# Final combine and layer-norm tail rebuilt in groups of four token tiles, with all eight PSUM banks and the normalise step on ScalarE

A Trainium2 kernel in raw Bass, reviewed for correctness before it was run.

## The reference

~~~python
import numpy as np
import jax
import jax.numpy as jnp
def _softmax(x, axis=-1):
    return jax.nn.softmax(x, axis=axis)
def _gelu(x):
    return jax.nn.gelu(x, approximate=True)
def _silu(x):
    return jax.nn.silu(x)
def _sigmoid(x):
    return jax.nn.sigmoid(x)
def _layernorm(x, axis=-1, eps=1e-05):
    m = jnp.mean(x, axis=axis, keepdims=True)
    v = jnp.var(x, axis=axis, keepdims=True)
    return (x - m) / jnp.sqrt(v + eps)
def _scatter_add(tgt, idx, src, axis=0):
    return tgt.at[idx].add(src)
def _segment_sum(src, seg, n):
    return jax.ops.segment_sum(src, seg, n)
kernel_name = 'mk_seq_postln_d1_jaxref_r4_1978d0'
def setup_inputs(seed: int=0):
    np.random.seed(seed)
    _w = jnp.asarray
    def _L0_attn_setup():
        import jax, jax.numpy as jnp
        import numpy as np
        import math
        B, S, DM, H = (4, 1024, 256, 16)
        HD = DM // H
        key = jax.random.key(seed)
        ks = jax.random.split(key, 5)
        def xavier(k, shape):
            bound = math.sqrt(6.0 / (shape[0] + shape[1]))
            return jax.random.uniform(k, shape, jnp.float32, -bound, bound)
        return {'x': jax.random.normal(ks[0], (B, S, DM), jnp.float32), 'Wq': xavier(ks[1], (DM, DM)), 'Wk': xavier(ks[2], (DM, DM)), 'Wv': xavier(ks[3], (DM, DM)), 'Wfc': xavier(ks[4], (DM, DM))}
    _L0_attn_in = _L0_attn_setup()
    def _L0_ffn_setup():
        import jax, jax.numpy as jnp
        import numpy as np
        from jax import lax
        B, S, H = (2, 256, 256)
        I = 128
        E = 32
        TOP_K = 4
        N_GROUP = 4
        TOPK_GROUP = 2
        SCALE = 2.5
        N_SHARED = 2
        SH_I = I * N_SHARED
        def _route(tokens, router_weight, router_bias):
            logits = tokens.astype(jnp.float32) @ router_weight.astype(jnp.float32).T
            scores = jax.nn.sigmoid(logits)
            sfc = scores + router_bias[None, :]
            T = tokens.shape[0]
            grp = sfc.reshape(T, N_GROUP, E // N_GROUP)
            group_scores = lax.top_k(grp, 2)[0].sum(-1)
            _, gidx = lax.top_k(group_scores, TOPK_GROUP)
            gmask = jax.nn.one_hot(gidx, N_GROUP, dtype=sfc.dtype).sum(1)
            smask = jnp.broadcast_to(gmask[:, :, None], (T, N_GROUP, E // N_GROUP)).reshape(T, E)
            tmp = jnp.where(smask > 0, sfc, 0.0)
            _, topk_idx = lax.top_k(tmp, TOP_K)
            topk_w = jnp.take_along_axis(scores, topk_idx, axis=1)
            topk_w = topk_w / (topk_w.sum(-1, keepdims=True) + 1e-20)
            topk_w = topk_w * SCALE
            return (topk_idx, topk_w)
        key = jax.random.key(seed)
        ks = jax.random.split(key, 10)
        std = 0.02
        return {'hidden_states': jax.random.normal(ks[0], (B, S, H), jnp.float32), 'router_weight': jax.random.normal(ks[1], (E, H), jnp.float32) * std, 'router_bias': jnp.zeros((E,), jnp.float32), 'gate_w': jax.random.normal(ks[2], (E, I, H), jnp.float32) * std, 'up_w': jax.random.normal(ks[3], (E, I, H), jnp.float32) * std, 'down_w': jax.random.normal(ks[4], (E, H, I), jnp.float32) * std, 'shared_gate_w': jax.random.normal(ks[5], (SH_I, H), jnp.float32) * std, 'shared_up_w': jax.random.normal(ks[6], (SH_I, H), jnp.float32) * std, 'shared_down_w': jax.random.normal(ks[7], (H, SH_I), jnp.float32) * std}
    _L0_ffn_in = _L0_ffn_setup()
    _d = {'L0_attn_x': _L0_attn_in['x'], 'L0_attn_Wq': _L0_attn_in['Wq'], 'L0_attn_Wk': _L0_attn_in['Wk'], 'L0_attn_Wv': _L0_attn_in['Wv'], 'L0_attn_Wfc': _L0_attn_in['Wfc'], 'L0_ffn_router_weight': _L0_ffn_in['router_weight'], 'L0_ffn_router_bias': _L0_ffn_in['router_bias'], 'L0_ffn_gate_w': _L0_ffn_in['gate_w'], 'L0_ffn_up_w': _L0_ffn_in['up_w'], 'L0_ffn_down_w': _L0_ffn_in['down_w'], 'L0_ffn_shared_gate_w': _L0_ffn_in['shared_gate_w'], 'L0_ffn_shared_up_w': _L0_ffn_in['shared_up_w'], 'L0_ffn_shared_down_w': _L0_ffn_in['shared_down_w']}
    _x0 = _d['L0_attn_x']
    _d['L0_attn_x'] = jax.random.normal(jax.random.fold_in(jax.random.key(seed), 1), (4, 1024, 256), dtype=_x0.dtype)
    del _x0
    return _d
def reference(L0_attn_x, L0_attn_Wq, L0_attn_Wk, L0_attn_Wv, L0_attn_Wfc, L0_ffn_router_weight, L0_ffn_router_bias, L0_ffn_gate_w, L0_ffn_up_w, L0_ffn_down_w, L0_ffn_shared_gate_w, L0_ffn_shared_up_w, L0_ffn_shared_down_w):
    def _L0_attn_ref(x, Wq, Wk, Wv, Wfc):
        import jax, jax.numpy as jnp
        import numpy as np
        import math
        B, S, DM, H = (4, 1024, 256, 16)
        HD = DM // H
        b, s, dm = x.shape
        h, hd = (H, dm // H)
        Q = (x @ Wq.T).reshape(b, s, h, hd)
        K = (x @ Wk.T).reshape(b, s, h, hd)
        V = (x @ Wv.T).reshape(b, s, h, hd)
        scores = jnp.einsum('bshd,bstd->bsht', Q, K) / math.sqrt(hd)
        attn = jax.nn.softmax(scores, axis=-1)
        out = jnp.einsum('bsht,bstd->bshd', attn, V).reshape(b, s, dm)
        return out @ Wfc.T
    def _L0_ffn_ref(hidden_states, router_weight, router_bias, gate_w, up_w, down_w, shared_gate_w, shared_up_w, shared_down_w):
        import jax, jax.numpy as jnp
        import numpy as np
        from jax import lax
        B, S, H = (2, 256, 256)
        I = 128
        E = 32
        TOP_K = 4
        N_GROUP = 4
        TOPK_GROUP = 2
        SCALE = 2.5
        N_SHARED = 2
        SH_I = I * N_SHARED
        def _route(tokens, router_weight, router_bias):
            logits = tokens.astype(jnp.float32) @ router_weight.astype(jnp.float32).T
            scores = jax.nn.sigmoid(logits)
            sfc = scores + router_bias[None, :]
            T = tokens.shape[0]
            grp = sfc.reshape(T, N_GROUP, E // N_GROUP)
            group_scores = lax.top_k(grp, 2)[0].sum(-1)
            _, gidx = lax.top_k(group_scores, TOPK_GROUP)
            gmask = jax.nn.one_hot(gidx, N_GROUP, dtype=sfc.dtype).sum(1)
            smask = jnp.broadcast_to(gmask[:, :, None], (T, N_GROUP, E // N_GROUP)).reshape(T, E)
            tmp = jnp.where(smask > 0, sfc, 0.0)
            _, topk_idx = lax.top_k(tmp, TOP_K)
            topk_w = jnp.take_along_axis(scores, topk_idx, axis=1)
            topk_w = topk_w / (topk_w.sum(-1, keepdims=True) + 1e-20)
            topk_w = topk_w * SCALE
            return (topk_idx, topk_w)
        tokens = hidden_states.reshape(-1, H)
        topk_idx, topk_w = _route(tokens, router_weight, router_bias)
        gate_vals = jax.nn.silu(jnp.einsum('th,eih->tei', tokens, gate_w))
        up_vals = jnp.einsum('th,eih->tei', tokens, up_w)
        hidden_vals = gate_vals * up_vals
        expert_out = jnp.einsum('tei,ehi->teh', hidden_vals, down_w)
        sel = jnp.take_along_axis(expert_out, topk_idx[:, :, None], axis=1)
        mixed = (sel * topk_w[:, :, None].astype(sel.dtype)).sum(1)
        mixed = mixed.reshape(hidden_states.shape)
        sg = jax.nn.silu(jnp.einsum('bsh,ih->bsi', hidden_states, shared_gate_w))
        su = jnp.einsum('bsh,ih->bsi', hidden_states, shared_up_w)
        shared = jnp.einsum('bsi,hi->bsh', sg * su, shared_down_w)
        return mixed + shared
    x = L0_attn_x
    x = _layernorm(x + _L0_attn_ref(x, L0_attn_Wq, L0_attn_Wk, L0_attn_Wv, L0_attn_Wfc), axis=-1)
    x = _layernorm(x + _L0_ffn_ref(x, L0_ffn_router_weight, L0_ffn_router_bias, L0_ffn_gate_w, L0_ffn_up_w, L0_ffn_down_w, L0_ffn_shared_gate_w, L0_ffn_shared_up_w, L0_ffn_shared_down_w), axis=-1)
    return x
_drawn_inputs = setup_inputs
def setup_inputs(seed=0):
    import zlib
    import numpy as np
    out = dict(_drawn_inputs(seed))
    spreads = {'L0_ffn_router_bias': (0.0, 0.51)}
    factors = {'L0_ffn_router_weight': 4.564,
     'L0_ffn_gate_w': 3.824,
     'L0_ffn_up_w': 3.778,
     'L0_ffn_down_w': 3.778,
     'L0_ffn_shared_gate_w': 3.405,
     'L0_ffn_shared_up_w': 3.363,
     'L0_ffn_shared_down_w': 3.368}
    for name, (base, spread) in spreads.items():
        noise = np.random.default_rng([zlib.crc32(name.encode()), seed]).standard_normal(out[name].shape)
        drawn = base * np.exp(spread * noise) if base else spread * noise
        out[name] = jnp.asarray(drawn.astype(out[name].dtype))
    for name, factor in factors.items():
        out[name] = (out[name] * factor).astype(out[name].dtype)
    return out
~~~

## The kernel before

This version passed the check below.

Parts that the change does not touch are left out, as marked.

~~~python
from contextlib import ExitStack
import concourse.bass as bass
from concourse import mybir
F32 = mybir.dt.float32
BF16 = mybir.dt.bfloat16
U32 = mybir.dt.uint32
I32 = mybir.dt.int32
ALU = mybir.AluOpType
ACT = mybir.ActivationFunctionType
AX = mybir.AxisListType.X
P = 128
NTOK, DM = 4096, 256
NT = NTOK // P
KC = DM // P
NH = 16
HD = DM // NH
NE, EI = 32, 128
TOPK, NGROUP = 4, 4
GSZ = NE // NGROUP
SHI = 256
SCALE = 2.5
EPS = 1e-5
CT = 512
CH = NTOK // CT
TPC = CT // P
SLOT = 8
GRP = CT // SLOT
QB, KB = 2, 4
HALF = 2
SUP = GRP // 4 // HALF
ROW = DM + 8
ID, WT = DM, DM + 1
FILL_ACT, FILL_SP = 10, 20
QUAD = 4
MAXTILES = NTOK * TOPK // P + NE - 1
EBITS = 5
assert NE == 1 << EBITS
SLOTS = 2 * P
PADS = SLOTS + SLOTS // QUAD
REGION = NTOK + P
XROWS = NE * REGION + QUAD * P
NOWHERE = 1 << 18
assert MAXTILES + QUAD <= SLOTS
class Tile:
    def __init__(self, pair, par, ways=2):
        self.pair, self.par, self.ways, self.n = pair, par, ways, pair * ways + par
    def ago(self, k):
        q = self.par - k
        return Tile(self.pair + q // self.ways, q % self.ways, self.ways)
    @property
    def exists(self):
        return not isinstance(self.n, int) or 0 <= self.n < NT
    def since(self, k):
        return not isinstance(self.n, int) or self.n >= k
def each_step(eng, first, last, lead, lag, body, ways=2, unroll=2):
    size = ways * unroll
    lo = -(-(lag + ways) // size) * size
    hi = (NT - lead) // size * size
    for s in range(first, lo):
        body(Tile(s // ways, s % ways, ways))
    with eng.Fori(lo // size, hi // size) as block:
        for s in range(size):
            body(Tile(block * unroll + s // ways, s % ways, ways))
    for s in range(hi, last + 1):
        body(Tile(s // ways, s % ways, ways))
def chunk(n):
    return 0 <= n < CH
def build(nc, xT, x, wqkv, wfc, wr, rbias, wsgu, wsd, wgu, wd, out):
    xs = nc.dram_tensor("expert_rows", [XROWS, ROW], F32).ap()
    z = nc.dram_tensor("pick_rows", [TOPK * NTOK, DM], F32).ap()
    q_slots = nc.dram_tensor("q_slots", [CH, SLOT, DM, GRP], F32).ap()
    k_slots = nc.dram_tensor("k_slots", [CH, SLOT, DM, GRP], F32).ap()
    v_slots = nc.dram_tensor("v_slots", [CH, SLOT, DM, GRP], F32).ap()
    o_slots = nc.dram_tensor("o_slots", [CH, SLOT, DM, GRP], F32).ap()
    with ExitStack() as ctx:
        def sb(name, shape, dt=F32):
            return ctx.enter_context(nc.sbuf_tensor(name, shape, dt))
        def bank(name):
            return ctx.enter_context(nc.psum_tensor(name, [P, 512], F32))
        def sem(name):
            return ctx.enter_context(nc.semaphore(name))
        def over(tensor, at, *shape):
            size = 1
            for n in shape:
                size *= n
            part = tensor[:, at:at + size]
            if len(shape) == 2:
                return part.rearrange("p (a b) -> p a b", a=shape[0])
            if len(shape) == 3:
                return part.rearrange("p (a b c) -> p a b c", a=shape[0], b=shape[1])
            return part
        wqkv_sb = sb("wqkv_sb", [P, KC, 3 * DM])
        wfc_sb = sb("wfc_sb", [P, KC, DM])
# ... lines 94 to 118 left out
        PT = over(wgu_sb, 14336, HALF, 512)
        O_sb = over(wgu_sb, 15360, HD * GRP)
        xT_sb = [over(wd_sb, i * 1024, KC, CT) for i in range(2)]
        QT = over(wd_sb, 2048, KC, CT)
        KT = over(wd_sb, 3072, KC, CT)
        VT = over(wd_sb, 4096, KC, CT)
        OT = [over(wd_sb, 5120 + i * 1024, KC, CT) for i in range(2)]
        WD_EARLY, GU_EARLY = 5120 // DM, 6144 // (KC * 2 * EI)
# ... lines 127 to 138 left out
        rstdt = sb("rstdt", [P, TPC])
        sx = sb("sx", [P, NT * DM])
        stage = sb("stage", [P, TPC, TOPK, ROW])
        eneg = sb("eneg", [P, TPC * NE])
# ... lines 143 to 151 left out
        best = sb("best", [P, TPC, 8])
        bidx = sb("bidx", [P, TPC, 8], U32)
        onehot = sb("onehot", [P, TPC, TOPK, NE], BF16)
        wsel = sb("wsel", [P, TPC, TOPK, NE])
        w4 = sb("w4", [P, TPC, TOPK])
        wsum = sb("wsum", [P, TPC])
        wsum1 = sb("wsum1", [P, TPC])
        wrec = sb("wrec", [P, TPC])
        idw = sb("idw", [P, TPC, TOPK, 2])
        ranks_sb = sb("ranks_sb", [P, TPC + 1, NE])
        rank = sb("rank", [P, TPC, TOPK])
        pos = sb("pos", [P, TPC, TOPK], U32)
        mv = [sb(f"mv{i}", [P, 2]) for i in range(4)]
        veps = [sb(f"veps{i}", [P, 1]) for i in range(4)]
        rstd = [sb(f"rstd{i}", [P, 1]) for i in range(4)]
        cnt_u = sb("cnt_u", [P, NE], U32)
        ntile_u = sb("ntile_u", [P, NE], U32)
        ntile = sb("ntile", [P, NE])
        tend = sb("tend", [P, NE])
        ones_e = sb("ones_e", [P, NE])
        past = sb("past", [P, 2, NE])
        pend = sb("pend", [P, 2, NE])
        slot_e = sb("slot_e", [P, 2])
        slot_first = sb("slot_first", [P, 2])
        slot_k = sb("slot_k", [P, 2])
        slot_row = sb("slot_row", [P, 4])
        region0 = sb("region0", [P, NE])
        tab = sb("tab", [1, PADS + NE + 8], I32)
        pack = [sb(f"pack{i}", [1, SLOTS // QUAD]) for i in range(2)]
        packed = sb("packed", [1, SLOTS // QUAD], U32)
        before = sb("before", [1, SLOTS // QUAD], U32)
        quadf = sb("quadf", [P, 1], U32)
        ids = [sb(f"ids{i}", [P, 2], U32) for i in range(2)]
        meta = [sb(f"meta{i}", [P, 2, 2]) for i in range(2)]
        xtT = [over(prod, i * 2 * DM, 2 * KC * P) for i in range(2)]
        chT = over(prod, 4 * DM, 2 * P)
        y_sb = [over(prod, (5 + 2 * i) * DM, 2, DM) for i in range(2)]
        xt = [over(prod, 9 * DM + i * 2 * ROW, 2, ROW) for i in range(2)]
        cth = [over(prod, 9 * DM + 4 * ROW + i * 2 * EI, 2, EI) for i in range(2)]
        cgth = over(prod, 9 * DM + 4 * ROW + 4 * EI, 2, EI)
        ch = over(prod, 9 * DM + 4 * ROW + 6 * EI, 2, EI)
        DWAYS = 4
        zt = [over(wgu_sb, i * TOPK * DM, TOPK, DM) for i in range(DWAYS)]
        z2 = [over(wgu_sb, (DWAYS * TOPK + i * 2) * DM, 2, DM) for i in range(DWAYS)]
        o2 = [over(wgu_sb, (DWAYS * (TOPK + 2) + i) * DM, DM) for i in range(DWAYS)]
        banks = [bank(f"bank{i}") for i in range(8)]
        tr_ps = banks[3]
        SEMS = """xT_loaded0 xT_loaded1 x_loaded0 x_loaded1 qkv_w small_w big_w consts pads cast zeros bits masks
        q_wr k_wr v_wr o_wr q_rd k_rd v_rd o_rd
        proj_ready evac s_ready smax qk_shift exp_ready p_sum p_rec p_norm pT ptx_ready o_ready o_copied
        y_ready res_ready st mvs veps_ready rstd_ready x1_ready
        x1T_ps x1T_copied logits_ready eneg_ready gu_ready th_ready gth_ready hs_ready sd_ready sx_ready
        route onehot_ready idw_ready staged rank_ready rk pos_ready scat0 scat1 scat2 scat3
        b tabT tab_ready filled_act filled_sp filled_pool
        xt0 xt1 cX_ps cX_copied cmeta ids_ready cgu_ps cth_ready cgth_ready ch_ready chT_ps chT_copied cy_ps cy_copied
        yscat0 yscat1
        z_loaded0 z_loaded1 z_loaded2 z_loaded3 d_a d_ps dst_ready dmv_ready dveps_ready drstd_ready o2_ready
        stored0 stored1 stored2 stored3""".split()
        S = {name: sem(name) for name in SEMS}
        xT_loaded = [S["xT_loaded0"], S["xT_loaded1"]]
        x_loaded = [S["x_loaded0"], S["x_loaded1"]]
        scattered = [S[f"scat{i}"] for i in range(TPC)]
        xt_loaded = [S["xt0"], S["xt1"]]
        y_scattered = [S["yscat0"], S["yscat1"]]
        z_loaded = [S[f"z_loaded{i}"] for i in range(4)]
        stored = [S[f"stored{i}"] for i in range(4)]
        NSMALL = 5 * 16
        NCONST = 13
        NBIG = 5
        QUADS = PADS + NE
        block = ctx.enter_context(nc.Block())
        def wait_apart(eng, semaphore, value):
            goal = value if isinstance(value, int) else eng.snap(eng.to_reg(value))
            eng.wait_ge(S["consts"], NCONST)
            eng.wait_ge(semaphore, goal)
        def n_quads(eng):
            eng.wait_ge(S["tab_ready"], 1)
            return eng.value_load(tab[0:1, QUADS:QUADS + 1], min_val=NTOK * TOPK // P // QUAD - 2,
                                  max_val=(MAXTILES + QUAD - 1) // QUAD - 2) + 2
        def fill_padding(eng, first, last, filled):
            with eng.Fori(first, last) as e:
                row = eng.value_load(tab[0:1, bass.ds(e + PADS, 1)], min_val=0, max_val=XROWS - P)
                eng.dma_start(xs[bass.ds(row, P), :], pad_rows[:, :]).then_inc(filled, 16)
        def slot_rows(dram, n):
            return dram[n].rearrange("t r g -> r t g")
        @block.sync
        def _(sp):
            def load_xT(n):
# ... lines 240 to 289 left out
            for s in range(CH + 2):
# ... lines 291 to 306 left out
                elif s == CH:
                    sp.wait_ge(S["v_wr"], 32 * CH)
                    sp.wait_ge(S["proj_ready"], 6 * CH)
                    sp.dma_start(wd_sb[:, 0:WD_EARLY * DM], wd[:, 0:WD_EARLY * DM]).then_inc(S["big_w"], 16)
                    sp.wait_ge(S["s_ready"], 2 * CH)
                    width = GU_EARLY * KC * 2 * EI
                    sp.dma_start(wgu_sb[:, 0:width], wgu[:, 0:width]).then_inc(S["big_w"], 16)
                if chunk(q):
                    write_o(q)
                if chunk(p):
                    read_v(p)
                if chunk(q):
                    read_o(q)
            sp.wait_ge(S["o_ready"], 2 * CH)
            sp.wait_ge(S["o_rd"], 32 * CH)
            half = (GU_EARLY + 10) * KC * 2 * EI
            sp.dma_start(wgu_sb[:, width:half], wgu[:, width:half]).then_inc(S["big_w"], 16)
            sp.dma_start(wgu_sb[:, half:], wgu[:, half:]).then_inc(S["big_w"], 16)
            sp.wait_ge(S["y_ready"], 2 * CH)
            sp.dma_start(wd_sb[:, WD_EARLY * DM:NE * DM], wd[:, WD_EARLY * DM:NE * DM])\
                .then_inc(S["big_w"], 16)
            quads = n_quads(sp)
            fill_padding(sp, FILL_ACT, FILL_SP, S["filled_sp"])
            for i in range(TPC):
                sp.wait_ge(scattered[i], 16 * TOPK * CH)
            sp.wait_ge(S["filled_act"], 16 * FILL_ACT)
            sp.wait_ge(S["filled_sp"], 16 * (FILL_SP - FILL_ACT))
            sp.wait_ge(S["filled_pool"], 16 * (NE - FILL_SP))
            sp.wait_ge(S["pads"], 16 * QUAD)
            def load_rows(pair, par, first):
                if not first:
                    sp.wait_ge(S["cX_ps"], 2 * pair + par - 1)
                    sp.wait_ge(S["cmeta"], 2 * pair + par - 1)
                for j in range(2):
                    row = sp.value_load(tab[0:1, bass.ds(pair * QUAD + 2 * par + j, 1)],
                                        min_val=0, max_val=XROWS - P)
                    sp.dma_start(xt[par][:, j, :], xs[bass.ds(row, P), :]).then_inc(xt_loaded[par], 16)
            load_rows(0, 0, True)
            load_rows(0, 1, True)
            with sp.Fori(1, quads) as quad:
                load_rows(quad, 0, False)
                load_rows(quad, 1, False)
            for par in range(2):
                sp.wait_ge(y_scattered[par], quads * 32)
            def load_z(t):
                if t.since(DWAYS):
                    sp.wait_ge(S["d_a"], t.n - (DWAYS - 1))
                sp.dma_start(zt[t.par][:, :, :],
                             z.rearrange("(n k) c -> n k c", k=TOPK)[bass.ds(t.n * P, P), :, :])\
                    .then_inc(z_loaded[t.par], 16)
            each_step(sp, 0, NT - 1, 0, 0, load_z, DWAYS, 1)
        @block.gpsimd
        def _(pool):
            pool.memset(V2, 0.0).then_inc(S["zeros"], 1)
            pool.memset(Q2, 0.0).then_inc(S["zeros"], 1)
            pool.memset(ident[:, :], 1.0).then_inc(S["consts"], 1)
            pool.memset(before_b[:, :], 1.0).then_inc(S["consts"], 1)
            pool.memset(ones_b[:, :], 1.0).then_inc(S["consts"], 1)
            pool.memset(neg_half[:, :], -0.5).then_inc(S["consts"], 1)
            pool.memset(pad_rows[:, :], 0.0).then_inc(S["consts"], 1)
            pool.iota(iota_e[:, :], [[1, NE]], base=0, channel_multiplier=0,
                      allow_small_or_imprecise_dtypes=True).then_inc(S["consts"], 1)
            pool.iota(slot_col[:, :], [[P, 2]], base=0, channel_multiplier=1,
# ... lines 370 to 377 left out
            pool.wait_ge(S["consts"], 9)
            pool.affine_select(out=ident[:, :], in_=ident[:, :], compare_op=ALU.is_equal, fill=0.0,
                               base=0, pattern=[[-1, P]], channel_multiplier=1).then_inc(S["consts"], 1)
            pool.affine_select(out=before_b[:, :], in_=before_b[:, :], compare_op=ALU.is_gt, fill=0.0,
# ... lines 382 to 387 left out
            def invert(b):
                pool.wait_ge(S["veps_ready"], b + 1)
                pool.tensor_tensor(rstdt[:, :], vepst[:, :], neg_half[:, :], ALU.pow).then_inc(S["rstd_ready"], 1)
            def expand(p, hf):
                pool.wait_ge(S["pT"], 2 * p + hf + 1)
                if p:
                    pool.wait_ge(S["o_ready"], 2 * p - 1 + hf)
                for t2 in range(QB):
                    pool.tensor_scalar(PTx[:, hf, :, t2 * NH:(t2 + 1) * NH],
                                       PT[:, hf, :].rearrange("p (i m) -> p i m", m=NH),
                                       t2_mask[:, t2:t2 + 1], None, ALU.mult).then_inc(S["ptx_ready"], 1)
            def scatter_rows(e):
                pool.wait_ge(S["pos_ready"], e + 1)
                for i in range(TPC):
                    pool.wait_ge(S["staged"], TPC * e + i + 1)
                    for k in range(TOPK):
                        pool.indirect_dma_start(
                            xs, bass.IndirectOffsetOnAxis(ap=pos[:, i, k:k + 1], axis=0),
                            stage[:, i, k, :], None, bounds_check=XROWS - 1,
                            oob_is_err=False).then_inc(scattered[i], 16)
            for s in range(CH + 4):
                p, b, e = s - 1, s - 3, s - 4
                if chunk(p):
                    for hf in range(HALF):
                        expand(p, hf)
                if chunk(b):
                    invert(b)
                if chunk(e):
                    scatter_rows(e)
            quads = n_quads(pool)
            fill_padding(pool, FILL_SP, NE, S["filled_pool"])
            def scatter_y(pair, par):
                wait_apart(pool, S["ids_ready"], pair * 2 + par + 1)
                wait_apart(pool, S["cy_copied"], pair * 2 + par + 1)
                for j in range(2):
                    pool.indirect_dma_start(
                        z, bass.IndirectOffsetOnAxis(ap=ids[par][:, j:j + 1], axis=0),
                        y_sb[par][:, j, :], None, bounds_check=TOPK * NTOK - 1,
                        oob_is_err=False).then_inc(y_scattered[par], 16)
            with pool.Fori(0, quads) as quad:
                scatter_y(quad, 0)
                scatter_y(quad, 1)
            with pool.Fori(0, NT // DWAYS) as group:
                for par in range(DWAYS):
                    pool.wait_ge(S["dveps_ready"], group * DWAYS + (par + 1))
                    pool.tensor_tensor(rstd[par][:, :], veps[par][:, :], neg_half[:, 0:1], ALU.pow)\
                        .then_inc(S["drstd_ready"], 1)
        def quads_with_ends(eng, quads, body):
            body(0, 0, False, True)
            body(0, 1, True, True)
            with eng.Fori(1, quads - 1) as quad:
                body(quad, 0, True, True)
                body(quad, 1, True, True)
            body(quads - 1, 0, True, True)
            body(quads - 1, 1, True, False)
        @block.scalar
        def _(act):
            act.wait_ge(S["consts"], NCONST)
            for i in range(QUAD):
                act.dma_start(xs[NE * REGION + i * P:NE * REGION + (i + 1) * P, :], pad_rows[:, :])\
                    .then_inc(S["pads"], 16)
            def exponents(p):
                for hf in range(HALF):
                    act.wait_ge(S["qk_shift"], 2 * p + hf + 1)
                    act.activation(expd[:, hf, :], soft[:, hf, :], ACT.Exp, scale=HD ** -0.5)\
                        .then_inc(S["exp_ready"], 1)
            def stage_rows(e):
# ... lines 455 to 489 left out
            def shared_inputs(b):
# ... lines 491 to 496 left out
                if b:
                    act.wait_ge(S["onehot_ready"], b)
                act.activation(eneg[:, :], banks[6][:, 0:TPC * NE], ACT.Exp, scale=-1.0).then_inc(S["eneg_ready"], 1)
                for f in range(2):
                    act.wait_ge(S["gu_ready"], 2 * b + f + 1)
                    if b:
                        act.wait_ge(S["hs_ready"], 2 * b - 1 + f)
                    act.activation(th[:, f, :], banks[2 * f][:, :], ACT.Tanh, scale=0.5).then_inc(S["th_ready"], 1)
            for s in range(CH + 4):
                a, p, q, b, e = s, s - 1, s - 2, s - 3, s - 4
# ... lines 507 to 519 left out
            def copy_xT(n, par):
                act.wait_ge(S["cX_ps"], n + 1)
                if not (isinstance(n, int) and n < 2):
                    act.wait_ge(S["cgu_ps"], n - 1)
                act.activation(xtT[par][:, :], banks[2][:, :], ACT.Copy).then_inc(S["cX_copied"], 1)
            def copy_y(n, par, old):
                act.wait_ge(S["cy_ps"], n + 1)
                if old is not None:
                    act.wait_ge(y_scattered[par], old)
                act.activation(y_sb[par][:, :, :], banks[6 + par][:, :], ACT.Copy)\
                    .then_inc(S["cy_copied"], 1)
            def pairs(quad, par, has_prev, has_next):
                n = quad * 2 + par
                if has_next:
                    copy_xT(n + 1, 1 - par)
                act.wait_ge(S["cgu_ps"], n + 1)
                act.activation(cth[par][:, :, :],
                               banks[par][:, :].rearrange("p (j f) -> p j f", j=2)[:, :, 0:EI],
                               ACT.Tanh, scale=0.5).then_inc(S["cth_ready"], 1)
                if has_prev:
                    first = isinstance(n, int) and n < 3
                    copy_y(n - 1, 1 - par, None if first else (quad * 32 if par else quad * 32 - 32))
            copy_xT(0, 0)
            quads_with_ends(act, quads, pairs)
            copy_y(quads * 2 - 1, 1, quads * 32 - 32)
            with act.Fori(0, NT // DWAYS) as group:
                for par in range(DWAYS):
                    act.wait_ge(S["o2_ready"], group * DWAYS + (par + 1))
                    act.dma_start(out[bass.ds((group * DWAYS + par) * P, P), :], o2[par][:, :])\
                        .then_inc(stored[par], 16)
            for par in range(DWAYS):
                act.wait_ge(stored[par], 16 * (NT // DWAYS))
        @block.tensor
        def _(pe):
            pe.wait_ge(S["consts"], NCONST)
            pe.wait_ge(S["qkv_w"], 16)
            def mm(dst, lhsT, rhs, k, n):
                return pe.matmul(dst, lhsT, rhs, start=(k == 0), stop=(k == n - 1))
            def out_project(b):
                pe.wait_ge(S["o_rd"], 32 * (b + 1))
                pe.wait_ge(S["evac"], 6 * min(b + 4, CH))
                if b:
                    pe.wait_ge(S["hs_ready"], 2 * b - 1)
                for i in range(TPC):
                    for k in range(KC):
                        last = mm(banks[i // 2][:, (i % 2) * DM:(i % 2 + 1) * DM],
                                  OT[b % 2][:, k, i * P:(i + 1) * P], wfc_sb[:, k, :], k, KC)
                    if i % 2:
# ... lines 568 to 596 left out
            def count_picks(e):
                pe.wait_ge(S["onehot_ready"], e + 1)
                pe.wait_ge(S["o_copied"], 2 * min(e + 2, CH - 1) + 1)
                if e:
                    pe.wait_ge(S["rk"], RK * e - (RK - 1))
# ... lines 602 to 642 left out
            def turn(b):
                pe.wait_ge(S["x1_ready"], TPC * (b + 1))
                pe.wait_ge(S["qk_shift"], 2 * min(b + 3, CH))
                if b:
                    pe.wait_ge(S["hs_ready"], 2 * b)
# ... lines 648 to 705 left out
            def pairs(quad, par, has_prev, has_next):
# ... lines 707 to 711 left out
                for j in range(2):
# ... lines 713 to 717 left out
                    for k in range(KC):
                        c = (j * KC + k) * P
                        last = mm(banks[par][:, j * 2 * EI:(j + 1) * 2 * EI], xtT[par][:, c:c + P],
                                  wgu_sb[:, bass.ds(woff + k * 2 * EI, 2 * EI)], k, KC)
                    if j == 0 and has_prev:
                        transpose_h(n - 1)
# ... lines 724 to 726 left out
            def transpose_h(n):
                pe.wait_ge(S["ch_ready"], 2 * n + 2)
                if not (isinstance(n, int) and n < 1):
                    pe.wait_ge(S["chT_copied"], n)
                for j in range(2):
                    last = pe.transpose(banks[3][:, j * P:(j + 1) * P], ch[:, j, :], ident[:, :])
                last.then_inc(S["chT_ps"], 1)
            word = [None]
            def down(n, par, slot):
                pe.wait_ge(S["chT_copied"], n + 1)
                if not (isinstance(n, int) and n < 2):
                    pe.wait_ge(S["cy_copied"], n - 1)
                for j in range(2):
                    last = mm(banks[6 + par][:, j * DM:(j + 1) * DM], chT[:, j * P:(j + 1) * P],
                              wd_sb[:, bass.ds(expert(word[0], slot + j) * DM, DM)], 0, 1)
                last.then_inc(S["cy_ps"], 1)
            transposes(0, 0, 0)
            quads_with_ends(pe, quads, pairs)
            transpose_h(quads * 2 - 1)
            down(quads * 2 - 1, 1, 2)
            def sum_rows(t):
                pe.wait_ge(S["d_a"], t.n + 1)
                if t.since(DWAYS):
                    pe.wait_ge(S["o2_ready"], t.n - (DWAYS - 1))
                for i in range(2):
                    mm(banks[t.par][:, 0:DM], ident[:, :], z2[t.par][:, i, :], i, 3)
                mm(banks[t.par][:, 0:DM], ident[:, :], sx[:, bass.ds(t.n * DM, DM)], 2, 3)\
                    .then_inc(S["d_ps"], 1)
            each_step(pe, 0, NT - 1, 0, 0, sum_rows, DWAYS, 1)
        @block.vector
        def _(dve):
            dve.memset(K2, 0.0).then_inc(S["zeros"], 1)
            dve.memset(stage[:, :, :, WT + 1:ROW], 0.0).then_inc(S["cast"], 1)
            dve.memset(ones_e[:, :], 1.0).then_inc(S["cast"], 1)
            dve.wait_ge(S["bits"], 2)
            dve.tensor_scalar(lower[:, :], lower[:, :], 0.0, None, ALU.is_gt).then_inc(S["masks"], 1)
            dve.tensor_scalar(bit_u[:, :], part_u[:, :], 4, 1, ALU.logical_shift_right, ALU.bitwise_and)\
                .then_inc(S["masks"], 1)
            dve.wait_ge(S["masks"], 2)
            dve.tensor_copy(t2_mask[:, 1:2], bit_u[:, :]).then_inc(S["masks"], 1)
            dve.wait_ge(S["masks"], 3)
            dve.tensor_scalar(t2_mask[:, 0:1], t2_mask[:, 1:2], -1.0, 1.0, ALU.mult, ALU.add).then_inc(S["masks"], 1)
            dve.wait_ge(S["masks"], 4)
            dve.wait_ge(S["consts"], NCONST)
            dve.wait_ge(S["small_w"], NSMALL)
            dve.wait_ge(S["cast"], 2)
            def residual(b):
                dve.wait_ge(x_loaded[b % 2], 16 * (b // 2 + 1))
                for pair in range(2):
                    dve.wait_ge(S["y_ready"], 2 * b + pair + 1)
                    dve.tensor_tensor(res[:, 2 * pair:2 * pair + 2, :], x_sb[b % 2][:, 2 * pair:2 * pair + 2, :],
                                      banks[pair][:, :].rearrange("p (i c) -> p i c", c=DM), ALU.add)\
                        .then_inc(S["res_ready"], 1)
                for i in range(TPC):
                    if i % 2 == 0:
                        dve.wait_ge(S["res_ready"], 2 * b + i // 2 + 1)
                    dve.bn_stats(stats[:, i, :], res[:, i, :]).then_inc(S["st"], 1)
                for i in range(TPC):
                    dve.wait_ge(S["st"], TPC * b + i + 1)
                    dve.bn_aggr(mvt[:, i, :], stats[:, i, :]).then_inc(S["mvs"], 1)
                dve.wait_ge(S["mvs"], TPC * (b + 1))
                dve.tensor_scalar(vepst[:, :], mvt[:, :, 1], EPS, None, ALU.add).then_inc(S["veps_ready"], 1)
            def normalise(b):
                dve.wait_ge(S["rstd_ready"], b + 1)
                if b >= 2:
                    dve.wait_ge(S["staged"], TPC * (b - 1))
                for i in range(TPC):
                    dve.tensor_scalar(x1[b % 2][:, i, :], res[:, i, :], mvt[:, i, 0:1], rstdt[:, i:i + 1],
                                      ALU.subtract, ALU.mult).then_inc(S["x1_ready"], 1)
            def score_view(hf):
                return banks[2 + hf][:, :].rearrange("p (i j) -> p i j", j=NH)
# ... lines 798 to 807 left out
            def weights(p, hf):
                dve.wait_ge(S["exp_ready"], 2 * p + hf + 1)
                dve.tensor_reduce(psum_row[:, hf, :], parts(expd, hf), AX, ALU.add).then_inc(S["p_sum"], 1)
                dve.wait_ge(S["p_sum"], 2 * p + hf + 1)
                dve.reciprocal(prec[:, hf, :], psum_row[:, hf, :]).then_inc(S["p_rec"], 1)
# ... lines 813 to 819 left out
            def add_shared(e):
                for pair in range(2):
                    dve.wait_ge(S["sd_ready"], 2 * e + pair + 1)
                    at = (TPC * e + 2 * pair) * DM
                    dve.tensor_tensor(sx[:, at:at + 2 * DM].rearrange("p (i c) -> p i c", c=DM),
# ... lines 825 to 827 left out
            def place(e):
# ... lines 829 to 836 left out
                dve.wait_ge(S["rk"], RK * e + 2)
                dve.tensor_reduce(rank[:, :, :], wsel[:, :, :, :], AX, ALU.add).then_inc(S["rk"], 1)
                dve.wait_ge(S["rk"], RK * e + 3)
                for i in range(TPC):
                    if e:
                        dve.wait_ge(scattered[i], 16 * TOPK * e)
                dve.scalar_tensor_tensor(out=pos[:, :, :], in0=bidx[:, :, 0:TOPK], scalar=float(REGION),
                                         in1=rank[:, :, :], op0=ALU.mult, op1=ALU.add).then_inc(S["pos_ready"], 1)
            def gated(b, f):
                dve.wait_ge(S["th_ready"], 2 * b + f + 1)
                dve.scalar_tensor_tensor(out=th[:, f, :], in0=th[:, f, :], scalar=1.0, in1=banks[2 * f][:, :],
                                         op0=ALU.add, op1=ALU.mult).then_inc(S["gth_ready"], 1)
                dve.wait_ge(S["gth_ready"], 2 * b + f + 1)
                if b and f == 0:
                    dve.wait_ge(S["sd_ready"], 2 * b)
                dve.scalar_tensor_tensor(out=hsT[:, f, :], in0=th[:, f, :], scalar=0.5, in1=banks[2 * f + 1][:, :],
                                         op0=ALU.mult, op1=ALU.mult).then_inc(S["hs_ready"], 1)
            def route(b):
                done = [0]
                def at(ins):
                    done[0] += 1
                    return ins.then_inc(S["route"], 1)
                def after():
                    dve.wait_ge(S["route"], b * ROUTE + done[0])
# ... lines 861 to 920 left out
                dve.scalar_tensor_tensor(out=idw[:, :, :, 1], in0=w4[:, :, :], scalar=SCALE / 2,
                                         in1=wrec[:, :].unsqueeze(2).broadcast_to([P, TPC, TOPK]),
                                         op0=ALU.mult, op1=ALU.mult).then_inc(S["idw_ready"], 1)
                dve.tensor_scalar(idw[:, :, :, 0], outid[:, :, :], float(b * CT * TOPK), None, ALU.add)\
                    .then_inc(S["idw_ready"], 1)
# ... lines 926 to 941 left out
            def at(ins):
                steps[0] += 1
                return ins.then_inc(S["b"], 1)
            def after():
                dve.wait_ge(S["b"], steps[0])
            dve.wait_ge(S["rk"], RK * (CH - 1) + 1)
            at(dve.tensor_scalar(cnt_u[:, :], ranks_sb[:, TPC, :], float(P - 1), None, ALU.add))
            after()
# ... lines 950 to 1001 left out
            def pairs(quad, par, has_prev, has_next):
# ... lines 1003 to 1007 left out
                dve.scalar_tensor_tensor(out=cgth[:, :, :], in0=cth[par][:, :, :], scalar=1.0,
                                         in1=g_u[:, :, 0:EI], op0=ALU.add, op1=ALU.mult)\
                    .then_inc(S["cgth_ready"], 1)
                dve.wait_ge(S["cgth_ready"], n + 1)
# ... lines 1012 to 1014 left out
                for j in range(2):
                    dve.scalar_tensor_tensor(out=ch[:, j, :], in0=cgth[:, j, :], scalar=meta[par][:, j, 1:2],
                                             in1=g_u[:, j, EI:2 * EI], op0=ALU.mult, op1=ALU.mult)\
                        .then_inc(S["ch_ready"], 1)
                dve.wait_ge(S["chT_ps"], n + 1)
                if has_prev:
                    dve.wait_ge(S["cy_ps"], n)
                dve.tensor_copy(chT[:, :], banks[3][:, 0:2 * P]).then_inc(S["chT_copied"], 1)
                if not (isinstance(n, int) and n < 2):
                    dve.wait_ge(y_scattered[par], quad * 32)
                dve.tensor_copy(ids[par][:, :], meta[par][:, :, 0]).then_inc(S["ids_ready"], 1)
            copy_meta(0, 0, 0)
            quads_with_ends(dve, quads, pairs)
            def dstep(t):
                a, b = t.ago(1), t.ago(2)
                if t.exists:
                    dve.wait_ge(z_loaded[t.par], t.pair * 16 + 16)
                    if t.since(DWAYS):
                        dve.wait_ge(S["d_ps"], t.n - (DWAYS - 1))
                    dve.tensor_tensor(z2[t.par][:, :, :], zt[t.par][:, 0:2, :], zt[t.par][:, 2:4, :], ALU.add)\
                        .then_inc(S["d_a"], 1)
                if b.exists:
                    dve.wait_ge(S["drstd_ready"], b.n + 1)
                    if b.since(DWAYS):
                        dve.wait_ge(stored[b.par], b.pair * 16)
                    dve.tensor_scalar(o2[b.par][:, :], banks[b.par][:, 0:DM], mv[b.par][:, 0:1],
                                      rstd[b.par][:, 0:1], ALU.subtract, ALU.mult)\
                        .then_inc(S["o2_ready"], 1)
                if a.exists:
                    dve.wait_ge(S["d_ps"], a.n + 1)
                    dve.bn_stats(stats[:, 0, :], banks[a.par][:, 0:DM]).then_inc(S["dst_ready"], 1)
                    wait_apart(dve, S["dst_ready"], a.n + 1)
                    dve.bn_aggr(mv[a.par][:, :], stats[:, 0, :]).then_inc(S["dmv_ready"], 1)
                    dve.wait_ge(S["dmv_ready"], a.n + 1)
                    dve.tensor_scalar(veps[a.par][:, :], mv[a.par][:, 1:2], EPS, None, ALU.add)\
                        .then_inc(S["dveps_ready"], 1)
            each_step(dve, 0, NT + 1, 0, 2, dstep, DWAYS, 1)
ROUTE = 39
RK = 3
BSTEPS = 13
def kernel(L0_attn_x, L0_attn_Wq, L0_attn_Wk, L0_attn_Wv, L0_attn_Wfc, L0_ffn_router_weight,
           L0_ffn_router_bias, L0_ffn_gate_w, L0_ffn_up_w, L0_ffn_down_w, L0_ffn_shared_gate_w,
           L0_ffn_shared_up_w, L0_ffn_shared_down_w):
    import numpy as np
    import concourse.bacc as bacc
    from concourse.bass_utils import run_bass_kernel_spmd
    def arr(a):
        return np.asarray(a)
    def chunked(w):
        w = arr(w)
        return np.ascontiguousarray(w.reshape(w.shape[0], -1, P).transpose(2, 1, 0))
    x = arr(L0_attn_x).reshape(NTOK, DM)
    def by_dim(w):
        return arr(w).reshape(NH, HD, DM).transpose(1, 0, 2).reshape(DM, DM)
    gate = arr(L0_ffn_gate_w).reshape(NE, EI, KC, P)
    up = arr(L0_ffn_up_w).reshape(NE, EI, KC, P)
    ins = {
        "xT": x.reshape(CH, CT, KC, P).transpose(0, 3, 2, 1).reshape(CH * P, KC * CT),
        "x": x,
        "wqkv": chunked(np.concatenate([by_dim(L0_attn_Wq), by_dim(L0_attn_Wk), arr(L0_attn_Wv)], axis=0)),
# ... lines 1075 to 1084 left out
    for name, a in ins.items():
        a = np.ascontiguousarray(a)
        arrays[f"in_{name}"] = a
        args.append(nc.dram_tensor(f"in_{name}", a.shape, mybir.dt.from_np(a.dtype), kind="ExternalInput").ap())
    args.append(nc.dram_tensor("out_0", (NTOK, DM), F32, kind="ExternalOutput").ap())
# ... lines 1090 to 1093 left out
~~~

## The change

The tail that sums the four expert rows of each token, adds the residual and shared output, and applies the last layer norm is changed from one 128-token tile at a time to eight groups of four tiles. Loads of the picked rows run up to four groups ahead into the freed gate/up weight buffer, VectorE halves them in place, and TensorE sums them with `sx` in PSUM, two tiles to a bank. The small per-token statistics are batched per group. The normalisation moves to ScalarE as one `Identity` activation per tile with per-partition scale and bias, so each group leaves in a single store.

~~~diff
--- before.py
+++ after.py
@@ -27,8 +27,9 @@
 GRP = CT // SLOT
 QB, KB = 2, 4
 HALF = 2
 SUP = GRP // 4 // HALF
+ZWAYS = 4
 ROW = DM + 8
 ID, WT = DM, DM + 1
 FILL_ACT, FILL_SP = 10, 20
 QUAD = 4
@@ -40,30 +41,8 @@
 REGION = NTOK + P
 XROWS = NE * REGION + QUAD * P
 NOWHERE = 1 << 18
 assert MAXTILES + QUAD <= SLOTS
-class Tile:
-    def __init__(self, pair, par, ways=2):
-        self.pair, self.par, self.ways, self.n = pair, par, ways, pair * ways + par
-    def ago(self, k):
-        q = self.par - k
-        return Tile(self.pair + q // self.ways, q % self.ways, self.ways)
-    @property
-    def exists(self):
-        return not isinstance(self.n, int) or 0 <= self.n < NT
-    def since(self, k):
-        return not isinstance(self.n, int) or self.n >= k
-def each_step(eng, first, last, lead, lag, body, ways=2, unroll=2):
-    size = ways * unroll
-    lo = -(-(lag + ways) // size) * size
-    hi = (NT - lead) // size * size
-    for s in range(first, lo):
-        body(Tile(s // ways, s % ways, ways))
-    with eng.Fori(lo // size, hi // size) as block:
-        for s in range(size):
-            body(Tile(block * unroll + s // ways, s % ways, ways))
-    for s in range(hi, last + 1):
-        body(Tile(s // ways, s % ways, ways))
 def chunk(n):
     return 0 <= n < CH
 def build(nc, xT, x, wqkv, wfc, wr, rbias, wsgu, wsd, wgu, wd, out):
     xs = nc.dram_tensor("expert_rows", [XROWS, ROW], F32).ap()
@@ -160,11 +139,13 @@
         idw = sb("idw", [P, TPC, TOPK, 2])
         ranks_sb = sb("ranks_sb", [P, TPC + 1, NE])
         rank = sb("rank", [P, TPC, TOPK])
         pos = sb("pos", [P, TPC, TOPK], U32)
-        mv = [sb(f"mv{i}", [P, 2]) for i in range(4)]
-        veps = [sb(f"veps{i}", [P, 1]) for i in range(4)]
-        rstd = [sb(f"rstd{i}", [P, 1]) for i in range(4)]
+        dstats = [sb(f"dstats{i}", [P, TPC, 6]) for i in range(2)]
+        dmv = [sb(f"dmv{i}", [P, TPC, 2]) for i in range(2)]
+        dveps = [sb(f"dveps{i}", [P, TPC]) for i in range(2)]
+        drstd = [sb(f"drstd{i}", [P, TPC]) for i in range(2)]
+        dnm = [sb(f"dnm{i}", [P, TPC]) for i in range(2)]
         cnt_u = sb("cnt_u", [P, NE], U32)
         ntile_u = sb("ntile_u", [P, NE], U32)
         ntile = sb("ntile", [P, NE])
         tend = sb("tend", [P, NE])
@@ -189,12 +170,11 @@
         xt = [over(prod, 9 * DM + i * 2 * ROW, 2, ROW) for i in range(2)]
         cth = [over(prod, 9 * DM + 4 * ROW + i * 2 * EI, 2, EI) for i in range(2)]
         cgth = over(prod, 9 * DM + 4 * ROW + 4 * EI, 2, EI)
         ch = over(prod, 9 * DM + 4 * ROW + 6 * EI, 2, EI)
-        DWAYS = 4
-        zt = [over(wgu_sb, i * TOPK * DM, TOPK, DM) for i in range(DWAYS)]
-        z2 = [over(wgu_sb, (DWAYS * TOPK + i * 2) * DM, 2, DM) for i in range(DWAYS)]
-        o2 = [over(wgu_sb, (DWAYS * (TOPK + 2) + i) * DM, DM) for i in range(DWAYS)]
+        zt = [over(wgu_sb, i * TPC * TOPK * DM, TPC * TOPK, DM).rearrange("p (t k) c -> p t k c", k=TOPK)
+              for i in range(ZWAYS)]
+        o2 = [over(wd_sb, i * TPC * DM, TPC, DM) for i in range(2)]
         banks = [bank(f"bank{i}") for i in range(8)]
         tr_ps = banks[3]
         SEMS = """xT_loaded0 xT_loaded1 x_loaded0 x_loaded1 qkv_w small_w big_w consts pads cast zeros bits masks
         q_wr k_wr v_wr o_wr q_rd k_rd v_rd o_rd
@@ -204,18 +184,17 @@
         route onehot_ready idw_ready staged rank_ready rk pos_ready scat0 scat1 scat2 scat3
         b tabT tab_ready filled_act filled_sp filled_pool
         xt0 xt1 cX_ps cX_copied cmeta ids_ready cgu_ps cth_ready cgth_ready ch_ready chT_ps chT_copied cy_ps cy_copied
         yscat0 yscat1
-        z_loaded0 z_loaded1 z_loaded2 z_loaded3 d_a d_ps dst_ready dmv_ready dveps_ready drstd_ready o2_ready
-        stored0 stored1 stored2 stored3""".split()
+        d_a d_ps dst_ready dmv_ready dveps_ready drstd_ready dnm_ready o2_ready stored0 stored1""".split()
         S = {name: sem(name) for name in SEMS}
         xT_loaded = [S["xT_loaded0"], S["xT_loaded1"]]
         x_loaded = [S["x_loaded0"], S["x_loaded1"]]
         scattered = [S[f"scat{i}"] for i in range(TPC)]
         xt_loaded = [S["xt0"], S["xt1"]]
         y_scattered = [S["yscat0"], S["yscat1"]]
-        z_loaded = [S[f"z_loaded{i}"] for i in range(4)]
-        stored = [S[f"stored{i}"] for i in range(4)]
+        z_loaded = [[sem(f"z_loaded{i}_{t}") for t in range(TPC)] for i in range(ZWAYS)]
+        stored = [S[f"stored{i}"] for i in range(2)]
         NSMALL = 5 * 16
         NCONST = 13
         NBIG = 5
         QUADS = PADS + NE
@@ -347,15 +326,16 @@
                 load_rows(quad, 0, False)
                 load_rows(quad, 1, False)
             for par in range(2):
                 sp.wait_ge(y_scattered[par], quads * 32)
-            def load_z(t):
-                if t.since(DWAYS):
-                    sp.wait_ge(S["d_a"], t.n - (DWAYS - 1))
-                sp.dma_start(zt[t.par][:, :, :],
-                             z.rearrange("(n k) c -> n k c", k=TOPK)[bass.ds(t.n * P, P), :, :])\
-                    .then_inc(z_loaded[t.par], 16)
-            each_step(sp, 0, NT - 1, 0, 0, load_z, DWAYS, 1)
+            for g in range(CH):
+                if g >= ZWAYS:
+                    sp.wait_ge(S["d_ps"], TPC * (g - ZWAYS + 1))
+                for t in range(TPC):
+                    at = (g * TPC + t) * P
+                    sp.dma_start(zt[g % ZWAYS][:, t, :, :],
+                                 z.rearrange("(n k) c -> n k c", k=TOPK)[at:at + P, :, :])\
+                        .then_inc(z_loaded[g % ZWAYS][t], 16)
         @block.gpsimd
         def _(pool):
             pool.memset(V2, 0.0).then_inc(S["zeros"], 1)
             pool.memset(Q2, 0.0).then_inc(S["zeros"], 1)
@@ -426,13 +406,14 @@
                         oob_is_err=False).then_inc(y_scattered[par], 16)
             with pool.Fori(0, quads) as quad:
                 scatter_y(quad, 0)
                 scatter_y(quad, 1)
-            with pool.Fori(0, NT // DWAYS) as group:
-                for par in range(DWAYS):
-                    pool.wait_ge(S["dveps_ready"], group * DWAYS + (par + 1))
-                    pool.tensor_tensor(rstd[par][:, :], veps[par][:, :], neg_half[:, 0:1], ALU.pow)\
-                        .then_inc(S["drstd_ready"], 1)
+            for g in range(CH):
+                pool.wait_ge(S["dveps_ready"], g + 1)
+                if g >= 2:
+                    pool.wait_ge(S["o2_ready"], g - 1)
+                pool.tensor_tensor(drstd[g % 2][:, :], dveps[g % 2][:, :], neg_half[:, :], ALU.pow)\
+                    .then_inc(S["drstd_ready"], 1)
         def quads_with_ends(eng, quads, body):
             body(0, 0, False, True)
             body(0, 1, True, True)
             with eng.Fori(1, quads - 1) as quad:
@@ -541,15 +522,22 @@
                     copy_y(n - 1, 1 - par, None if first else (quad * 32 if par else quad * 32 - 32))
             copy_xT(0, 0)
             quads_with_ends(act, quads, pairs)
             copy_y(quads * 2 - 1, 1, quads * 32 - 32)
-            with act.Fori(0, NT // DWAYS) as group:
-                for par in range(DWAYS):
-                    act.wait_ge(S["o2_ready"], group * DWAYS + (par + 1))
-                    act.dma_start(out[bass.ds((group * DWAYS + par) * P, P), :], o2[par][:, :])\
-                        .then_inc(stored[par], 16)
-            for par in range(DWAYS):
-                act.wait_ge(stored[par], 16 * (NT // DWAYS))
+            for g in range(CH):
+                act.wait_ge(S["dnm_ready"], g + 1)
+                if g >= 2:
+                    act.wait_ge(stored[g % 2], 16 * (g // 2))
+                for t in range(TPC):
+                    last = act.activation(o2[g % 2][:, t, :],
+                                          banks[2 * (g % 4) + t // 2][:, (t % 2) * DM:(t % 2 + 1) * DM],
+                                          ACT.Identity, bias=dnm[g % 2][:, t:t + 1], scale=drstd[g % 2][:, t:t + 1])
+                last.then_inc(S["o2_ready"], 1)
+                act.wait_ge(S["o2_ready"], g + 1)
+                act.dma_start(out[g * CT:(g + 1) * CT, :].rearrange("(t p) c -> p t c", p=P), o2[g % 2][:, :, :])\
+                    .then_inc(stored[g % 2], 16)
+            for i in range(2):
+                act.wait_ge(stored[i], 16 * (CH // 2))
         @block.tensor
         def _(pe):
             pe.wait_ge(S["consts"], NCONST)
             pe.wait_ge(S["qkv_w"], 16)
@@ -743,17 +731,19 @@
             transposes(0, 0, 0)
             quads_with_ends(pe, quads, pairs)
             transpose_h(quads * 2 - 1)
             down(quads * 2 - 1, 1, 2)
-            def sum_rows(t):
-                pe.wait_ge(S["d_a"], t.n + 1)
-                if t.since(DWAYS):
-                    pe.wait_ge(S["o2_ready"], t.n - (DWAYS - 1))
-                for i in range(2):
-                    mm(banks[t.par][:, 0:DM], ident[:, :], z2[t.par][:, i, :], i, 3)
-                mm(banks[t.par][:, 0:DM], ident[:, :], sx[:, bass.ds(t.n * DM, DM)], 2, 3)\
-                    .then_inc(S["d_ps"], 1)
-            each_step(pe, 0, NT - 1, 0, 0, sum_rows, DWAYS, 1)
+            for g in range(CH):
+                if g >= 4:
+                    pe.wait_ge(S["o2_ready"], g - 3)
+                for t in range(TPC):
+                    pe.wait_ge(S["d_a"], TPC * g + t + 1)
+                    to = banks[2 * (g % 4) + t // 2][:, (t % 2) * DM:(t % 2 + 1) * DM]
+                    at = (g * TPC + t) * DM
+                    mm(to, ident[:, :], sx[:, at:at + DM], 0, 3)
+                    for k in range(2):
+                        last = mm(to, ident[:, :], zt[g % ZWAYS][:, t, k, :], k + 1, 3)
+                    last.then_inc(S["d_ps"], 1)
         @block.vector
         def _(dve):
             dve.memset(K2, 0.0).then_inc(S["zeros"], 1)
             dve.memset(stage[:, :, :, WT + 1:ROW], 0.0).then_inc(S["cast"], 1)
@@ -1024,32 +1014,39 @@
                     dve.wait_ge(y_scattered[par], quad * 32)
                 dve.tensor_copy(ids[par][:, :], meta[par][:, :, 0]).then_inc(S["ids_ready"], 1)
             copy_meta(0, 0, 0)
             quads_with_ends(dve, quads, pairs)
-            def dstep(t):
-                a, b = t.ago(1), t.ago(2)
-                if t.exists:
-                    dve.wait_ge(z_loaded[t.par], t.pair * 16 + 16)
-                    if t.since(DWAYS):
-                        dve.wait_ge(S["d_ps"], t.n - (DWAYS - 1))
-                    dve.tensor_tensor(z2[t.par][:, :, :], zt[t.par][:, 0:2, :], zt[t.par][:, 2:4, :], ALU.add)\
-                        .then_inc(S["d_a"], 1)
-                if b.exists:
-                    dve.wait_ge(S["drstd_ready"], b.n + 1)
-                    if b.since(DWAYS):
-                        dve.wait_ge(stored[b.par], b.pair * 16)
-                    dve.tensor_scalar(o2[b.par][:, :], banks[b.par][:, 0:DM], mv[b.par][:, 0:1],
-                                      rstd[b.par][:, 0:1], ALU.subtract, ALU.mult)\
-                        .then_inc(S["o2_ready"], 1)
-                if a.exists:
-                    dve.wait_ge(S["d_ps"], a.n + 1)
-                    dve.bn_stats(stats[:, 0, :], banks[a.par][:, 0:DM]).then_inc(S["dst_ready"], 1)
-                    wait_apart(dve, S["dst_ready"], a.n + 1)
-                    dve.bn_aggr(mv[a.par][:, :], stats[:, 0, :]).then_inc(S["dmv_ready"], 1)
-                    dve.wait_ge(S["dmv_ready"], a.n + 1)
-                    dve.tensor_scalar(veps[a.par][:, :], mv[a.par][:, 1:2], EPS, None, ALU.add)\
-                        .then_inc(S["dveps_ready"], 1)
-            each_step(dve, 0, NT + 1, 0, 2, dstep, DWAYS, 1)
+            def add_picks(g):
+                for t in range(TPC):
+                    dve.wait_ge(z_loaded[g % ZWAYS][t], 16 * (g // ZWAYS + 1))
+                    dve.tensor_tensor(zt[g % ZWAYS][:, t, 0:2, :], zt[g % ZWAYS][:, t, 0:2, :],
+                                      zt[g % ZWAYS][:, t, 2:4, :], ALU.add).then_inc(S["d_a"], 1)
+            def scale_mean(g):
+                dve.wait_ge(S["drstd_ready"], g + 1)
+                if g >= 2:
+                    dve.wait_ge(S["o2_ready"], g - 1)
+                dve.scalar_tensor_tensor(out=dnm[g % 2][:, :], in0=dmv[g % 2][:, :, 0], scalar=-1.0,
+                                         in1=drstd[g % 2][:, :], op0=ALU.mult, op1=ALU.mult)\
+                    .then_inc(S["dnm_ready"], 1)
+            def moments(g):
+                for t in range(TPC):
+                    dve.wait_ge(S["d_ps"], TPC * g + t + 1)
+                    dve.bn_stats(dstats[g % 2][:, t, :],
+                                 banks[2 * (g % 4) + t // 2][:, (t % 2) * DM:(t % 2 + 1) * DM])\
+                        .then_inc(S["dst_ready"], 1)
+                for t in range(TPC):
+                    dve.wait_ge(S["dst_ready"], TPC * g + t + 1)
+                    dve.bn_aggr(dmv[g % 2][:, t, :], dstats[g % 2][:, t, :]).then_inc(S["dmv_ready"], 1)
+                dve.wait_ge(S["dmv_ready"], TPC * (g + 1))
+                dve.tensor_scalar(dveps[g % 2][:, :], dmv[g % 2][:, :, 1], EPS, None, ALU.add)\
+                    .then_inc(S["dveps_ready"], 1)
+            for g in range(CH + 2):
+                if chunk(g):
+                    add_picks(g)
+                if chunk(g - 2):
+                    scale_mean(g - 2)
+                if chunk(g - 1):
+                    moments(g - 1)
 ROUTE = 39
 RK = 3
 BSTEPS = 13
 def kernel(L0_attn_x, L0_attn_Wq, L0_attn_Wk, L0_attn_Wv, L0_attn_Wfc, L0_ffn_router_weight,
~~~

## The check

The check is the build for the chip, then a run in the instruction-level simulator with its race detector on. The run must end, and the outputs must be finite and agree with the reference within bounds. The ways it can end:

A. it passes
B. a data race: two accesses to the same memory (SBUF, PSUM or DRAM) that nothing orders, a PSUM bank conflict among them
C. a semaphore race: a wait that different increments can meet, or an increment or clear that is not ordered with a wait and can change what the wait sees
D. deadlock or hang: instructions wait on each other for ever, whether the build finds the cycle, the simulator stops, or the run times out
E. NaN or inf turns up in an output or on the way
F. wrong values: finite, but they differ from the reference by more than the check allows
G. a read of memory that was never written or still holds another tile's data, or an access out of bounds
H. the build refuses the kernel: no space, an operand or instruction that the hardware rules do not allow, or a check of the builder such as low-precision accumulation
I. the chip stops the program with an error

## The review, before the run

**PSUM banks (least trusted).** Group g uses banks `2 * (g % 4) + t // 2`, so tiles 0 and 1 share one bank and tiles 2 and 3 share the next, each in a 256-column half.
- TensorE raises `d_ps` once per tile and goes straight on to the next tile. Its only further wait is `d_a >= TPC * g + t + 1`.
- VectorE's `moments(g)` waits `S["d_ps"], TPC * g + t + 1` and runs `bn_stats` on that half.
- Take g=0. `d_ps >= 1` releases the read of bank 0, columns 0–255. The three matmuls of tile 1 into bank 0, columns 256–511, may then be waiting or running. They need only `d_a >= 2`, which VectorE raised in `add_picks(0)`.
- No wait makes VectorE see tile 1 finished first. `add_picks(g+1)` waits on loads, which wait at most on `d_ps` of group g-3. `scale_mean(g-1)` waits on group g-1. Tiles 2 and 3 repeat the problem.
- The columns are disjoint, so no value is corrupted in a plain memory model. Still, the Trainium skill's PSUM page says two engines in the same bank and quadrant collide even at different columns, and that guarding must be by bank.
- Running one group behind usually hides the overlap, but lag is not an order. If the fp32 matmuls are the slow stage, VectorE blocks on `d_ps` and reads exactly while the sibling half is written.
- The old tail gave each tile its own bank. `out_project` signals only under `if i % 2:`, and `residual` reads the whole bank after that.

**Bank reuse across groups.** Group g≥4 waits `o2_ready >= g - 3`, so ScalarE has finished group g-4. ScalarE starts on `dnm_ready >= g + 1`, after all the `bn_stats` of its group. Safe. First use of banks 0–7 follows the expert phase through `y_scattered`, `z_loaded` and `d_a`. Safe.

**Accumulation.** Within a bank the two groups run one after the other. The second start clears bits, not the first half's data. Flags are 0, 1, 2 of 3. Safe.

**zt.** 4 × 4096 floats is 16384, exactly the extent implied by `O_sb` ending at 15360 + 1024. Reload of g waits `d_ps >= 4(g - 3)`, which is all of group g-4, and each tile's `d_ps` follows its `d_a`. Safe.

**z_loaded.** There are sixteen semaphores with one DMA in flight each, and waits are 16 then 32. The second increment follows the first wait through `d_ps`. Safe.

**o2 over wd_sb.** The last `down` read precedes `y_scattered`, hence `dnm_ready`. Reuse waits `stored >= 16 * (g // 2)`, and the end waits for 64. Only the last of the four activations increments, which relies on ScalarE finishing in order; it is a strict FIFO engine. Probably safe.

**Small buffers.** `dveps[g%2]` is rewritten after `scale_mean(g-1)` has waited for `drstd_ready >= g`. `drstd` and `dnm` are rewritten after `o2_ready >= g - 1`. `dmv` is read by `scale_mean(g-2)` one step before `moments(g)` overwrites it, on the same engine with completed waits between. Safe.

**Deadlock.** `scale_mean(2)` at step 4 needs `o2_ready >= 1`, which comes from `scale_mean(0)` at step 2. `add_picks(4)` needs the reload after `d_ps >= 4`, satisfied after group 0. Later groups repeat this. No cycle.

**Build.** About 110 semaphores against the 256 on the core, of which some are reserved. Shapes match: `neg_half` is already used with `[P, TPC]` operands, and bias and scale are `[P, 1]`. No visible use of the removed `Tile` or `each_step` remains.

**Numerics.** `x * rstd + (-mean * rstd)` in fp32 equals the old form to rounding. The store pattern `(t p) c -> p t c` gives row g·512 + t·128 + p. Right.

Chances: A 0.35, B 0.56, C 0.02, D 0.02, E 0.005, F 0.015, G 0.01, H 0.015, I 0.005.

Forecast: B.

## The result

The version failed with a data race.

~~~text
PsumBankConflict: PSUM bank conflict (core 0): DVE READ(bank0) and the earlier PE WRITE(bank0) both use PSUM bank 0, partitions 0-31, and nothing orders them: the earlier instruction is PE instruction #2530 and engine DVE is only synchronized with PE instructions through #2527. Two engines may not access one 2048-byte PSUM bank within the same 32-partition quadrant at the same time, reads included and whether or not their bytes overlap (here partitions 0-127 on PE and 0-127 on DVE): the bank is one single-ported RAM per partition and the hardware does not arbitrate. On trn2 the NEFF runs to completion and NRT reports TRAINIUM_NC_ERROR_TYPE_PSUM_COLLISION (NRT_EXEC_COMPLETED_WITH_ERR, code 1004), a colliding read can return corrupted data and a colliding Activation or DVE write is mostly dropped; measured for every pairing of a PE write, an Activation read or write and a DVE read or write in one block, clean across quadrants and across banks. Order the two with a semaphore wait, or put them on different banks. (neuron-cc's scheduler fences such pairs, in a pass concourse does not run; Tile serializes the accesses to each PSUM bank.)
Prior Instruction I-4370 :  PE Matmult out=[dt.float32@bank0_set+256:[[512, 128], [1, 256]]] in=[dt.float32@wgu_sb_set+1280:[[16384, 128], [1, 256]], dt.float32@ident_set:[[128, 128], [1, 128]]] start_tensor_calc=False stop_tensor_calc=True tile_size=(128, 128) tile_position=(0, 0)  update:S[d_ps]++1
Current Instruction I-5812 : DVE BNStats wait:S[d_ps]>=1 out=[dt.float32@dstats0_set:[[24, 128], [1, 6]]] in=[dt.float32@bank0_set:[[512, 128], [1, 256]]]  update:S[dst_ready]++1
~~~

## The repair

A later version passed the same check. Against the failing version:

~~~diff
--- before.py
+++ after.py
@@ -1023,19 +1023,19 @@
             def scale_mean(g):
                 dve.wait_ge(S["drstd_ready"], g + 1)
                 if g >= 2:
                     dve.wait_ge(S["o2_ready"], g - 1)
                 dve.scalar_tensor_tensor(out=dnm[g % 2][:, :], in0=dmv[g % 2][:, :, 0], scalar=-1.0,
                                          in1=drstd[g % 2][:, :], op0=ALU.mult, op1=ALU.mult)\
                     .then_inc(S["dnm_ready"], 1)
             def moments(g):
                 for t in range(TPC):
-                    dve.wait_ge(S["d_ps"], TPC * g + t + 1)
+                    dve.wait_ge(S["d_ps"], TPC * g + 2 * (t // 2) + 2)
                     dve.bn_stats(dstats[g % 2][:, t, :],
                                  banks[2 * (g % 4) + t // 2][:, (t % 2) * DM:(t % 2 + 1) * DM])\
                         .then_inc(S["dst_ready"], 1)
                 for t in range(TPC):
                     dve.wait_ge(S["dst_ready"], TPC * g + t + 1)
                     dve.bn_aggr(dmv[g % 2][:, t, :], dstats[g % 2][:, t, :]).then_inc(S["dmv_ready"], 1)
                 dve.wait_ge(S["dmv_ready"], TPC * (g + 1))
                 dve.tensor_scalar(dveps[g % 2][:, :], dmv[g % 2][:, :, 1], EPS, None, ALU.add)\
                     .then_inc(S["dveps_ready"], 1)
~~~

## Why

**The fault.** Groups of four token tiles put two tiles in each PSUM bank, but the reader is still released one tile at a time. The PE side writes to

`to = banks[2 * (g % 4) + t // 2][:, (t % 2) * DM:(t % 2 + 1) * DM]`

With `DM` = 256 and 512 fp32 columns in a bank, tiles 0 and 1 of a group take the two halves of one bank. Tiles 2 and 3 take the halves of the next. Each tile ends with `last.then_inc(S["d_ps"], 1)`. The DVE side, in `moments`, waits

`dve.wait_ge(S["d_ps"], TPC * g + t + 1)`

and then runs `bn_stats` on that tile's half. For t = 0 this asks for one tile of the bank to be finished, not both.

**The order of events in the message.**
- The BNStats has `wait:S[d_ps]>=1` and writes the start of `dstats0`, so it is g = 0, t = 0. It reads columns 0 to 255 of bank 0.
- The Matmult writes `bank0_set+256` from `wgu_sb_set+1280`. In `zt[0]` a tile takes 1024 floats and a pick 256, so 1280 is t = 1, k = 1. The operands fit g = 0 or g = 4. Group 4 waits for `o2_ready` >= 1, which comes only after group 0's statistics, so it is g = 0.
- That Matmult is tile 1's last, the one that raises `d_ps` to 2.
- DVE is synchronized through PE #2527, and the conflicting write is #2530. The gap of three matches the three matmuls of tile 1.

No other wait closes the gap. Before `moments(0)`, DVE runs `add_picks(1)`. It waits on loads of group 1, which have no `d_ps` wait because `g >= ZWAYS` is false. In the other direction PE asks only `d_a` >= 2 before tile 1, and `add_picks(0)` gives that without regard to `bn_stats`. The half-banks are disjoint, but the tool counts by bank and quadrant.

The same holds by the code for t = 2 against tile 3, and for every group. The message shows only the first pair.

**The repair.** One line changes:

`dve.wait_ge(S["d_ps"], TPC * g + 2 * (t // 2) + 2)`

It gives 4g+2 for t = 0 and 1, and 4g+4 for t = 2 and 3. Only t = 0 and t = 2 get a new value, since t = 1 and t = 3 already waited for 4g+2 and 4g+4. Both tiles of a bank are now complete before either is read.

The next PE write to that bank is in group g+4. It waits for `o2_ready` >= g+1, which follows all `bn_stats` of group g through `dst_ready`, `dmv_ready`, `dveps_ready`, `drstd_ready` and `dnm_ready`.

This is a cure, not a way round the check, because a real wait on finished matmuls now stands between the accesses. It adds no cycle: PE needs `d_a` for all four tiles, and `add_picks(g)` raises it one step before `moments(g)`. The later version passed.

**What has nothing to do with it.** The in-place `add_picks`, the sixteen `z_loaded` semaphores, the `Identity` activation on ScalarE, the `o2` store and the small paired buffers are unchanged by the repair.

**Not settled.** Nothing shown tells whether the two accesses would overlap in time, since the checker objects to missing order. Putting each tile of a group in its own bank would also separate this pair, but the bank rotation would have to shrink (not run).

## On a chip

Yes, whenever the two accesses overlap: the Trainium skill's PSUM page says TensorE writes and VectorE reads in one bank and quadrant raise `PSUM_COLLISION` even at disjoint columns, and that colliding reads mostly return wrong data. Here that could corrupt the mean and variance of a tile, and a run in which the error is raised ends with status 1004. How often the overlap would occur is not shown.

## The review in hindsight

The review was right in both the letter and the place. The deciding step was to treat the bank, not the columns, as the unit to be ordered: "tiles 0 and 1 share one bank", while `d_ps` is raised "once per tile". It then worked out g = 0, t = 0, which is the very pair the tool reported.

It also asked whether some other wait could order the pair by accident. It followed `add_picks(g+1)` and `scale_mean(g-1)` and found that they reach only older groups. The comparison with `out_project`, which signals only under `if i % 2:`, showed the correct form inside the same kernel.

One remark has no support: "Running one group behind usually hides the overlap". No timing is shown for it. The review did not build on it, for its next words are "lag is not an order". The areas it closed as safe were left unchanged by the repair, and the repaired version passed.

## What to carry to other kernels

When a change packs two results into one PSUM bank, recount every wait that releases a reader of that bank: every write by another engine to the bank in the reader's quadrants must either be complete by that wait or be ordered after the read, whatever columns it touches. Here, with two tiles to a bank and a count per tile, the repair rounded the target up to the end of the pair. Running a stage one group behind gives no order without a wait.
